# Row and column bidirectional selective scan, group norm, gating, blurred channel mix

A Trainium2 kernel in raw Bass, and a series of changes to it. Each change is traced through the code, then its result is given.

For each image the kernel runs 64 tiles of four sequences, first along rows and then along columns, and each tile is scanned in both directions in 16 units. PE computes projections and spreads `delta` and its product with `u` from `ring` into PSUM, where three bf16 parts add up to the float32 value. ACT takes the exponentials, VectorE forms the input products and runs the scan, GpSimd multiplies by `Cb`, and PE sums the states into `py` before the gate and output projection. `sp` copies `parts` in four 32-partition blocks into the two slots of `ring`, and counting semaphores order each hand-over between engines and DMAs. After both orientations, group norm, gating, a residual and a 3x3 average with a channel mix produce the stored image.

## The inputs

The reference program's inputs, by name, type and shape:

~~~text
x: float32 [8, 64, 128, 128]
L0_conv_row_in_w: float32 [256, 64]
L0_conv_row_conv_w: float32 [128, 1, 4]
L0_conv_row_conv_b: float32 [128]
L0_conv_row_xp_w: float32 [36, 128]
L0_conv_row_dt_w: float32 [128, 4]
L0_conv_row_dt_b: float32 [128]
L0_conv_row_A_log: float32 [128, 16]
L0_conv_row_D: float32 [128]
L0_conv_row_out_w: float32 [64, 128]
L0_conv_col_in_w: float32 [256, 64]
L0_conv_col_conv_w: float32 [128, 1, 4]
L0_conv_col_conv_b: float32 [128]
L0_conv_col_xp_w: float32 [36, 128]
L0_conv_col_dt_w: float32 [128, 4]
L0_conv_col_dt_b: float32 [128]
L0_conv_col_A_log: float32 [128, 16]
L0_conv_col_D: float32 [128]
L0_conv_col_out_w: float32 [64, 128]
L0_conv_gn_w: float32 [64]
L0_conv_gn_b: float32 [64]
L1_conv_conv_w: float32 [64, 64]
L1_conv_conv_b: float32 [64]
~~~

## The kernel

This version passes the check below.

~~~python
from contextlib import ExitStack
import concourse.bass as bass
from concourse import mybir
ALU = mybir.AluOpType
ACT = mybir.ActivationFunctionType
F32 = mybir.dt.float32
BF16 = mybir.dt.bfloat16
P = 128
TAPS = 4
STATES = 16
SEQS = 4
UNITS = 16
SUMS = UNITS // 2
BC_SLOTS = (10, 12, 13, 14)
SILU_FLOOR = -44.0
GN_GROUPS = 4
GN_EPS = 1e-5
def unit_parts(unit):
    return (unit // 2) % 2, unit // 4, (2 * (unit % 2), 2 * (unit % 2) + 1)
def build(nc, x, inT, convT, xpT, xpdt, dtT, alog, chan, outT, gn, mixT, eye, sel, statesum, groupmean, out):
    B, C, H, W = x.shape
    DI = 2 * C
    L = W
    TOK = SEQS * L
    TILES = H // SEQS
    PER_IMAGE = 2 * TILES
    HALF = H // 2
    PIX = HALF * W
    S = W + TAPS - 1
    PAD = TAPS - 1
    XP = (H + 2 * PAD) * S + PAD
    GW = W + 2
    GR = HALF + 2
    HS_AT = GR * GW
    assert H == W == P and DI == P and HS_AT + GR * W <= XP
    with ExitStack() as ctx:
        def sb(name, shape, dt=F32):
            return ctx.enter_context(nc.sbuf_tensor(name, shape, dt))
        def sem(name):
            return ctx.enter_context(nc.semaphore(name))
        xp = sb("xp", [P, XP])
        xrec = sb("xrec", [P, PIX])
        u = sb("u", [P, 2, TOK])
        delta = sb("delta", [P, 2, TOK])
        parts = sb("parts", [P, 3, 2, 2 * TOK], BF16)
        ring = sb("ring", [3 * 32, 2, 2, 2 * TOK], BF16)
        Bb = sb("Bb", [P, 2, 2, TOK])
        Cb = sb("Cb", [P, 2, 2, TOK])
        tmp0 = sb("tmp0", [P, 2, TOK])
        tmp1 = sb("tmp1", [P, 2, TOK])
        tmp2 = sb("tmp2", [P, 2, TOK])
        decay = sb("decay", [P, 2, 2, SEQS, L])
        hid = sb("hid", [P, 2, 2, TOK])
        hc = sb("hc", [P, 4, 2, TOK])
        zs = sb("zs", [P, 2, TOK])
        yg = sb("yg", [P, TOK])
        conv_w = sb("conv_w", [P, 2, 4, P])
        z_w = sb("z_w", [P, 2, P])
        dt_w = sb("dt_w", [P, 2, P])
        B_w = sb("B_w", [P, 2, P])
        C_w = sb("C_w", [P, 2, P])
        D_w = sb("D_w", [P, 2, P])
        out_w = sb("out_w", [P, 2, C])
        A_s = sb("A_s", [P, 2, STATES])
        chan_s = sb("chan_s", [P, 2, 3])
        gn_s = sb("gn_s", [P, 3])
        sel_s = sb("sel_s", [3 * 32, 4, P], BF16)
        sum_s = sb("sum_s", [P, 4, 32])
        mean_s = sb("mean_s", [P, P])
        mix_s = sb("mix_s", [P, P])
        stats = sb("stats", [P, PIX // 512, 6])
        st = sb("st", [P, 16])
        pd = ctx.enter_context(nc.psum_tensor("pd", [P, 2, 2, 512], F32))
        pu = ctx.enter_context(nc.psum_tensor("pu", [P, 2, 512], F32))
        py = ctx.enter_context(nc.psum_tensor("py", [P, 512], F32))
        pre = ctx.enter_context(nc.psum_tensor("pre", [P, 512], F32))
        loaded = sem("weights_loaded")
        w_dve = sem("weights_made")
        w_exp = sem("a_exp_done")
        w_pe = sem("dt_product_ready")
        x_loaded = sem("x_loaded")
        pads_ready = sem("pads_ready")
        delta_ready = sem("delta_ready")
        du_ready = sem("du_ready")
        hc_used = sem("hc_used")
        conv_ready = sem("conv_ready")
        z_ready = sem("z_ready")
        dpre_ready = sem("dpre_ready")
        bc_ready = sem("bc_ready")
        out_ready = sem("out_ready")
        skip_done = sem("skip_done")
        ring_loaded = [[sem(f"ring_loaded_{t}_{k}") for k in range(2)] for t in ("delta", "du")]
        exp_done = sem("exp_done")
        silu_step = sem("silu_step")
        z_step = sem("z_step")
        dpre_read = sem("dpre_read")
        sp_step = sem("sp_step")
        split_step = sem("split_step")
        bc_read = sem("bc_read")
        mulb_done = sem("mulb_done")
        scan_done = sem("scan_done")
        conv_read = sem("conv_read")
        z_read = sem("z_read")
        u_ready = sem("u_ready")
        zs_ready = sem("zs_ready")
        gate_done = sem("gate_done")
        corr_done = sem("corr_done")
        log_done = sem("log_done")
        delta_made = sem("delta_made")
        du_made = sem("du_made")
        drest_done = sem("drest_done")
        dparts_ready = sem("dparts_ready")
        xrec_done = sem("xrec_done")
        mulc_done = sem("mulc_done")
        urest_done = sem("urest_done")
        uparts_ready = sem("uparts_ready")
        g_loaded = sem("g_loaded")
        stat_done = sem("stat_done")
        gm_ready = sem("gm_ready")
        rstd_step = sem("rstd_step")
        norm_done = sem("norm_done")
        floor_done = sem("floor_done")
        gate_step = sem("gate_step")
        act_done = sem("act_done")
        g_done = sem("g_done")
        halo_loaded = sem("halo_loaded")
        edge_done = sem("edge_done")
        rows_step = sem("rows_step")
        rows_done = sem("rows_done")
        mix_ready = sem("mix_ready")
        final_done = sem("final_done")
        stored = sem("stored")
        ST = 1088
        def scratch(o, at, n):
            return xrec[:, o * ST + at:o * ST + at + n]
        in_t = [scratch(o, 0, 256) for o in range(2)]
        cw_t = [scratch(o, 256, 512) for o in range(2)]
        xp_t = [scratch(o, 768, 36) for o in range(2)]
        al_t = [scratch(o, 804, 16) for o in range(2)]
        xd_t = [scratch(o, 820, P) for o in range(2)]
        dt_t = [scratch(o, 948, P) for o in range(2)]
        eye_t = xrec[:, 2 * ST:2 * ST + P]
        mix_t = xrec[:, 2 * ST + P:2 * ST + 2 * P]
        sel_t = xrec[0:3 * 32, 2 * ST + 2 * P:2 * ST + 6 * P]
        def window(o, i, odd, shift):
            if o == 0:
                at = (i * SEQS + (HALF if odd else 0) + PAD) * S + PAD + shift
                return xp[:, bass.ds(at, SEQS * S)].rearrange("p (s w) -> p s w", w=S)[:, :, 0:L]
            at = i * 2 * SEQS + (SEQS if odd else 0) + PAD + (PAD + shift) * S
            return xp[:, bass.ds(at, L * S)].rearrange("p (t w) -> p w t", w=S)[:, 0:SEQS, :]
        def tokens(ap, backward):
            a = ap.rearrange("p (s t) -> p s t", s=SEQS)
            return a[:, :, L - 1::-1] if backward else a
        g_all = xp[:, 0:GR * GW].rearrange("p (r w) -> p r w", w=GW)
        rows_all = xp[:, HS_AT:HS_AT + GR * W].rearrange("p (r w) -> p r w", w=W)
        sig_all = xp[:, HS_AT:HS_AT + PIX]
        CH = PIX // 8
        CR = CH // W
        def chunk(ap, c):
            return ap[:, c * CH:(c + 1) * CH]
        def g_chunk(c):
            return g_all[:, 1 + c * CR:1 + (c + 1) * CR, 1:1 + W]
        def phases(eng, start, body, flush):
            with eng.Fori(0, B) as b:
                for o in range(2):
                    n0 = b * PER_IMAGE + o * TILES
                    start(b, o, n0)
                    body(o, 0, n0, 0, True, False)
                    with eng.Fori(0, TILES // 2 - 1) as k:
                        body(o, k, n0 + 2 * k + 1, 1, False, False)
                        body(o, k + 1, n0 + 2 * k + 2, 0, False, False)
                    body(o, TILES // 2 - 1, n0 + TILES - 1, 1, False, True)
                    flush(b, o, n0 + TILES - 1)
                    if o == 1:
                        yield b
        block = ctx.enter_context(nc.Block())
        @block.sync
        def _(sp):
            for o in range(2):
                for h in range(2):
                    sp.dma_start(in_t[o][C * h:C * h + C, :], inT[o]).then_inc(loaded, 16)
                sp.dma_start(cw_t[o], convT[o].partition_broadcast(P)).then_inc(loaded, 16)
                sp.dma_start(xp_t[o], xpT[o]).then_inc(loaded, 16)
                sp.dma_start(al_t[o], alog[o]).then_inc(loaded, 16)
                sp.dma_start(xd_t[o][0:4, :], xpdt[o]).then_inc(loaded, 16)
                sp.dma_start(dt_t[o][0:4, :], dtT[o]).then_inc(loaded, 16)
                sp.dma_start(chan_s[:, o, :], chan[o]).then_inc(loaded, 16)
                sp.dma_start(out_w[:, o, :], outT[o]).then_inc(loaded, 16)
            for h in range(2):
                sp.dma_start(gn_s[C * h:C * h + C, :], gn).then_inc(loaded, 16)
                sp.dma_start(mix_t[C * h:C * h + C, 0:C], mixT).then_inc(loaded, 16)
            sp.dma_start(eye_t, eye).then_inc(loaded, 16)
            sp.dma_start(sel_t, sel).then_inc(loaded, 16)
            sp.dma_start(sum_s[:].rearrange("p j m -> p (j m)"), statesum).then_inc(loaded, 16)
            sp.dma_start(mean_s[:], groupmean).then_inc(loaded, 16)
            def interior(lo, shift):
                at = PAD * S + PAD - shift
                a = xp[lo:lo + C, at:at + H * S].rearrange("p (r w) -> p r w", w=S)
                return a[:, :, 0:W]
            def load_ring(n, first):
                for j in range(4):
                    if j > (1 if first else 0):
                        sp.wait_ge(du_ready, n * UNITS + 4 * j - 4)
                    for t in range(2):
                        if j == 0:
                            sp.wait_ge((dparts_ready, uparts_ready)[t], n + 1)
                        for k in range(3):
                            sp.dma_start(ring[32 * k:32 * k + 32, j % 2, t, :],
                                         parts[32 * j:32 * j + 32, k, t, :]).then_inc(ring_loaded[t][j % 2], 16)
            def tiles(n0):
                load_ring(n0, True)
                with sp.Fori(1, TILES) as i:
                    load_ring(n0 + i, False)
            with sp.Fori(0, B) as b:
                image = x[bass.ds(b, 1)].rearrange("a c h w -> (a c) h w")
                pads = sp.snap(b * 2 + 1)
                sp.wait_ge(final_done, b * 16)
                sp.wait_ge(pads_ready, pads)
                sp.dma_start(interior(0, 0), image).then_inc(x_loaded, 16)
                sp.dma_start(interior(C, 1), image).then_inc(x_loaded, 16)
                tiles(b * PER_IMAGE)
                sp.wait_ge(z_ready, b * PER_IMAGE + TILES)
                sp.dma_start(interior(C, S), image).then_inc(x_loaded, 16)
                tiles(b * PER_IMAGE + TILES)
                sp.wait_ge(z_ready, b * PER_IMAGE + PER_IMAGE)
                for h in range(2):
                    sp.dma_start(g_all[C * h:C * h + C, 1:1 + HALF, 1:1 + W],
                                 image[:, HALF * h:HALF * h + HALF, :]).then_inc(g_loaded, 16)
                sp.wait_ge(g_done, b * 8 + 8)
                sp.dma_start(g_all[0:C, GR - 1, 1:1 + W], g_all[C:P, 1, 1:1 + W]).then_inc(halo_loaded, 16)
                sp.dma_start(g_all[C:P, 0, 1:1 + W], g_all[0:C, GR - 2, 1:1 + W]).then_inc(halo_loaded, 16)
                result = out[bass.ds(b, 1)].rearrange("a c h w -> (a c) (h w)")
                for c in range(4):
                    sp.wait_ge(final_done, b * 16 + 4 * c + 4)
                    for h in range(2):
                        sp.dma_start(result[:, h * PIX + c * (PIX // 4):h * PIX + (c + 1) * (PIX // 4)],
                                     xrec[C * h:C * h + C, c * (PIX // 4):(c + 1) * (PIX // 4)]
                                     ).then_inc(stored, 16)
            sp.wait_ge(stored, B * 128)
        N_LOADS = 2 * 9 + 4 + 4
        @block.tensor
        def _(pe):
            pe.wait_ge(loaded, 16 * N_LOADS)
            for o in range(2):
                if o == 1:
                    pe.wait_ge(w_dve, 1)
                pe.matmul(pre[:, 0:P], xd_t[o][0:4, :], dt_t[o][0:4, :], start=True, stop=True).then_inc(w_pe, 1)
            pe.wait_ge(w_dve, 3)
            def conv(o, i, odd, m, direction):
                w = conv_w[:, o, 2 * direction:2 * direction + 2, :]
                first, second = ((-3, -1), (0, 2))[direction]
                pe.matmul(pre[:, :], w[:, 0, :], window(o, i, odd, first), start=True, stop=False)
                pe.matmul(pre[:, :], w[:, 1, :], window(o, i, odd, second),
                          start=False, stop=True).then_inc(conv_ready, 1)
            def fill_z(o, i, odd, m):
                pe.wait_ge(conv_read, m * 2 + 2)
                pe.matmul(pre[:, :], z_w[:, o, :], window(o, i, odd, 0), start=True, stop=True).then_inc(z_ready, 1)
            def fill_dpre(o, m, direction):
                if direction:
                    pe.wait_ge(dpre_read, m * 2 + 1)
                pe.matmul(pre[:, :], dt_w[:, o, :], u[:, direction, :],
                          start=True, stop=True).then_inc(dpre_ready, 1)
            def fill_bc(o, m, k):
                if k == 0:
                    pe.wait_ge(dpre_read, m * 2 + 2)
                else:
                    pe.wait_ge(bc_read, m * 4 + k)
                pe.matmul(pre[:, :], (B_w, C_w)[k // 2][:, o, :], u[:, k % 2, :],
                          start=True, stop=True).then_inc(bc_ready, 1)
            def spread_one(n, unit, tensor, banks, ready):
                d, j, quads = unit_parts(unit)
                if unit % 4 == 0:
                    pe.wait_ge(ring_loaded[tensor][j % 2], n * 96 + 48 * (j // 2) + 48)
                for k, q in enumerate(quads):
                    mm = pe.matmul(banks[:, k, :], sel_s[:, q, :], ring[:, j % 2, tensor, d * TOK:(d + 1) * TOK],
                                   start=True, stop=True)
                mm.then_inc(ready, 1)
            def spread(n, unit, with_delta, with_du, first):
                if with_delta:
                    if not (first and unit < 2):
                        pe.wait_ge(exp_done, n * UNITS + unit - 1)
                    spread_one(n, unit, 0, pd[:, unit % 2], delta_ready)
                if with_du:
                    if not (first and unit == 1):
                        pe.wait_ge(mulb_done, n * UNITS + unit - 1)
                    if unit == 0:
                        spread_one(n - 1, UNITS - 1, 1, pu, du_ready)
                    else:
                        spread_one(n, unit - 1, 1, pu, du_ready)
            def state_sum(n, c):
                d, j = c % 2, c // 2
                pe.wait_ge(mulc_done, n * UNITS + 2 * c + 2)
                for q in range(4):
                    mm = pe.matmul(py[32 * q:32 * q + 32, :], sum_s[:, j, :],
                                   tokens(hc[:, (2 * c + q // 2) % 4, q % 2, :], d),
                                   start=False, stop=(c == SUMS - 1), skip_group_check=True)
                mm.then_inc(hc_used, 1)
            def skip_term(o, n, first):
                if not first:
                    pe.wait_ge(gate_done, n)
                pe.matmul(py[:, :], D_w[:, o, :], u[:, 0, :], start=True, stop=False, skip_group_check=True)
                pe.matmul(py[:, :], D_w[:, o, :], tokens(u[:, 1, :], 1), start=False, stop=False,
                          skip_group_check=True).then_inc(skip_done, 1)
            def fill_out(o, m, odd):
                pe.wait_ge(gate_done, m + 1)
                if o == 0:
                    pe.matmul(pre[C * odd:C * odd + C, :], out_w[:, o, :], yg[:, :],
                              start=True, stop=True).then_inc(out_ready, 1)
                else:
                    v = yg[:, :].rearrange("p (s t) -> p s t", s=SEQS)
                    for h in range(2):
                        mm = pe.matmul(pre[C * h:C * h + C, 0:SEQS * HALF], out_w[:, o, :],
                                       v[:, :, HALF * h:HALF * h + HALF], start=True, stop=True)
                    mm.then_inc(out_ready, 1)
            def start(b, o, n0):
                pe.wait_ge(x_loaded, b * 48 + (32 if o == 0 else 48))
                pe.wait_ge(pads_ready, b * 2 + o + 1)
                pe.wait_ge(xrec_done, n0)
                conv(o, 0, 0, n0, 0)
                pe.wait_ge(conv_read, n0 * 2 + 1)
                conv(o, 0, 0, n0, 1)
                fill_z(o, 0, 0, n0)
                pe.wait_ge(z_read, n0 + 1)
                pe.wait_ge(u_ready, n0 + 1)
                for d in range(2):
                    fill_dpre(o, n0, d)
                for k in range(4):
                    fill_bc(o, n0, k)
            def body(o, k, n, par, first, last):
                m, mpar, mi = n + 1, 1 - par, (k + 1 if par else k)
                for s in range(UNITS):
                    spread(n, s, True, not (first and s == 0), first)
                    if not first:
                        if s == 1:
                            state_sum(n - 1, SUMS - 2)
                        if s == 3:
                            state_sum(n - 1, SUMS - 1)
                        if s == 6:
                            if last:
                                pe.wait_ge(bc_read, n * 4 + 4)
                            else:
                                pe.wait_ge(z_read, m + 1)
                            fill_out(o, n - 1, 1 - par)
                    if not last:
                        if s == 0:
                            pe.wait_ge(bc_read, n * 4 + 4)
                            conv(o, mi, mpar, m, 0)
                        if s == 2:
                            pe.wait_ge(conv_read, m * 2 + 1)
                            conv(o, mi, mpar, m, 1)
                        if s == 4:
                            fill_z(o, mi, mpar, m)
                        if s == 7:
                            if first:
                                pe.wait_ge(z_read, m + 1)
                            else:
                                pe.wait_ge(xrec_done, n)
                            pe.wait_ge(u_ready, m + 1)
                            fill_dpre(o, m, 0)
                        if s == 8:
                            fill_dpre(o, m, 1)
                        if s in BC_SLOTS:
                            fill_bc(o, m, BC_SLOTS.index(s))
                    if s == 5:
                        skip_term(o, n, first)
                    if s % 2 and s >= 5:
                        state_sum(n, (s - 5) // 2)
            def flush(b, o, n):
                spread(n + 1, 0, False, True, False)
                state_sum(n, SUMS - 2)
                state_sum(n, SUMS - 1)
                pe.wait_ge(xrec_done, n)
                fill_out(o, n, 1)
            for b in phases(pe, start, body, flush):
                pe.wait_ge(stat_done, b * 10 + 3)
                pe.matmul(pre[:, 0:2], mean_s[:], st[:, 0:2], start=True, stop=True).then_inc(gm_ready, 1)
                for c in range(PIX // 512):
                    if c % 4 == 0:
                        pe.wait_ge(rows_done, b * 4 + c // 4 + 1)
                    if c >= 4:
                        pe.wait_ge(final_done, b * 16 + c - 3)
                    for r in range(3):
                        mm = pe.matmul(pd[:, (c // 2) % 2, c % 2, :], mix_s[:],
                                       rows_all[:, SEQS * c + r:SEQS * c + r + SEQS, :],
                                       start=(r == 0), stop=(r == 2))
                    mm.then_inc(mix_ready, 1)
        @block.scalar
        def _(act):
            act.preload_act_table_set("natural_log_exp_and_others")
            act.wait_ge(loaded, 16 * N_LOADS)
            for o in range(2):
                act.activation(A_s[:, o, :], al_t[o], ACT.Exp).then_inc(w_exp, 1)
            act.wait_ge(w_dve, 3)
            def exps(o, n, unit, first):
                _, j, quads = unit_parts(unit)
                act.wait_ge(delta_ready, n * UNITS + unit + 1)
                if not (first and unit < 2):
                    act.wait_ge(scan_done, n * UNITS + unit - 1)
                for k, q in enumerate(quads):
                    v = pd[:, unit % 2, k, :].rearrange("p (s t) -> p s t", s=SEQS)
                    ins = act.activation(decay[:, unit % 2, k, :, 1:L], v[:, :, 1:L], ACT.Exp,
                                         scale=A_s[:, o, 4 * j + q:4 * j + q + 1])
                ins.then_inc(exp_done, 1)
            def silu_sigmoid(m, step):
                t0, t1 = tmp0[:].rearrange("p d t -> p (d t)"), tmp1[:].rearrange("p d t -> p (d t)")
                if step == 0:
                    act.wait_ge(conv_read, m * 2 + 2)
                    act.activation(t1, t0, ACT.Exp, scale=-1.0).then_inc(silu_step, 1)
                elif step == 1:
                    act.wait_ge(silu_step, m * 3 + 1)
                    act.activation(t1, t1, ACT.Ln, bias=1.0).then_inc(silu_step, 1)
                else:
                    act.wait_ge(silu_step, m * 3 + 2)
                    act.activation(t1, t1, ACT.Exp, scale=-1.0).then_inc(silu_step, 1)
            def z_sigmoid(m, step):
                zin, zout = tmp2[:, 0, :], tmp2[:, 1, :]
                if step == 0:
                    act.wait_ge(z_read, m + 1)
                    act.activation(zout, zin, ACT.Exp, scale=-1.0).then_inc(z_step, 1)
                elif step == 1:
                    act.wait_ge(z_step, m * 3 + 1)
                    act.activation(zout, zout, ACT.Ln, bias=1.0).then_inc(z_step, 1)
                else:
                    act.wait_ge(z_step, m * 3 + 2)
                    act.activation(zout, zout, ACT.Exp, scale=-1.0).then_inc(z_step, 1)
            def read_dpre(o, m, d):
                act.wait_ge(dpre_ready, m * 2 + d + 1)
                act.activation(tmp0[:, d, :], pre[:, :], ACT.Abs, bias=chan_s[:, o, 1:2])
                act.activation(delta[:, d, :], pre[:, :], ACT.Relu, bias=chan_s[:, o, 1:2]).then_inc(dpre_read, 1)
            def softplus(m, step):
                t0, t1, t2 = (t[:].rearrange("p d t -> p (d t)") for t in (tmp0, tmp1, tmp2))
                if step == 0:
                    act.wait_ge(dpre_read, m * 2 + 2)
                    act.activation(t0, t0, ACT.Exp, scale=-1.0).then_inc(sp_step, 1)
                elif step == 1:
                    act.wait_ge(sp_step, m * 3 + 1)
                    act.activation(t1, t0, ACT.Ln, bias=1.0).then_inc(sp_step, 1)
                else:
                    act.wait_ge(zs_ready, m + 1)
                    act.activation(t2, t0, ACT.Identity, bias=1.0).then_inc(sp_step, 1)
            def split(m, step):
                part, tensor = divmod(step, 2)
                if step == 0:
                    for t in range(2):
                        for k in range(2):
                            act.wait_ge(ring_loaded[t][k], m * 96)
                    act.wait_ge(delta_made, m + 1)
                elif step == 1:
                    act.wait_ge(du_made, m + 1)
                else:
                    act.wait_ge((drest_done, urest_done)[tensor], m + 1)
                whole = ((delta, tmp1), (tmp2, tmp0))[part][tensor]
                act.activation(parts[:, part, tensor, :], whole[:].rearrange("p d t -> p (d t)"),
                               ACT.Copy).then_inc(split_step, 1)
            def read_bc(m, par, k):
                act.wait_ge(bc_ready, m * 4 + k + 1)
                act.activation((Bb, Cb)[k // 2][:, par, k % 2, :], pre[:, :], ACT.Copy).then_inc(bc_read, 1)
            def start(b, o, n0):
                act.wait_ge(xrec_done, n0)
                for step in range(3):
                    silu_sigmoid(n0, step)
                for step in range(3):
                    z_sigmoid(n0, step)
                for d in range(2):
                    read_dpre(o, n0, d)
                for step in range(3):
                    softplus(n0, step)
                for step in range(4):
                    split(n0, step)
                for k in range(4):
                    read_bc(n0, 0, k)
            def body(o, k, n, par, first, last):
                m, mpar = n + 1, 1 - par
                for s in range(UNITS):
                    exps(o, n, s, first)
                    if last:
                        continue
                    if 3 <= s <= 5:
                        silu_sigmoid(m, s - 3)
                    if s == 6:
                        z_sigmoid(m, 0)
                        z_sigmoid(m, 1)
                    if s == 7:
                        z_sigmoid(m, 2)
                        read_dpre(o, m, 0)
                    if s == 8:
                        read_dpre(o, m, 1)
                        softplus(m, 0)
                    if s == 9:
                        softplus(m, 1)
                        softplus(m, 2)
                    if s == 12:
                        split(m, 0)
                        split(m, 1)
                    if s == 13:
                        split(m, 2)
                    if s == 14:
                        split(m, 3)
                    if s in BC_SLOTS:
                        read_bc(m, mpar, BC_SLOTS.index(s))
            for b in phases(act, start, body, lambda b, o, n: None):
                act.wait_ge(stat_done, b * 10 + 7)
                act.activation(st[:, 6:7], st[:, 5:6], ACT.Ln).then_inc(rstd_step, 1)
                act.wait_ge(rstd_step, b * 2 + 1)
                act.activation(st[:, 7:8], st[:, 6:7], ACT.Exp, scale=-0.5).then_inc(rstd_step, 1)
                act.wait_ge(stat_done, b * 10 + 10)
                for c in range(8):
                    act.activation(chunk(xrec, c), chunk(xrec, c), ACT.Identity, bias=st[:, 10:11],
                                   scale=st[:, 8:9]).then_inc(norm_done, 1)
                for c in range(8):
                    t = chunk(sig_all, c)
                    act.wait_ge(floor_done, b * 8 + c + 1)
                    act.activation(t, chunk(xrec, c), ACT.Exp, scale=-1.0).then_inc(gate_step, 1)
                    act.wait_ge(gate_step, b * 24 + 3 * c + 1)
                    act.activation(t, t, ACT.Ln, bias=1.0).then_inc(gate_step, 1)
                    act.wait_ge(gate_step, b * 24 + 3 * c + 2)
                    act.activation(t, t, ACT.Exp, scale=-1.0).then_inc(gate_step, 1)
        @block.vector
        def _(dve):
            dve.memset(decay[:], 0.0)
            dve.memset(z_w[:], 0.0)
            dve.memset(mix_s[:], 0.0).then_inc(edge_done, 1)
            dve.wait_ge(edge_done, 1)
            dve.wait_ge(loaded, 16 * N_LOADS)
            for o in range(2):
                for m, (lower, upper) in enumerate(((0, 1), (2, 3), (3, 2), (1, 0))):
                    for h, tap in ((0, lower), (1, upper)):
                        r = slice(C * h, C * h + C)
                        dve.tensor_tensor(conv_w[r, o, m, :], in_t[o][r, 0:P], cw_t[o][r, tap * P:tap * P + P], ALU.mult)
                dve.tensor_copy(z_w[0:C, o, :], in_t[o][0:C, P:2 * P])
                for w, at in ((B_w, 4), (C_w, 4 + STATES)):
                    dve.tensor_copy(w[:, o, :].rearrange("p (c n) -> p c n", n=STATES),
                                    xp_t[o][:, at:at + STATES].unsqueeze(1).to_broadcast([P, P // STATES, STATES]))
                dve.tensor_scalar(D_w[:, o, :], eye_t, chan_s[:, o, 2:3], None, ALU.mult)
                dve.tensor_scalar(out_w[:, o, :], out_w[:, o, :], 0.25, None, ALU.mult)
                dve.wait_ge(w_exp, o + 1)
                dve.tensor_scalar(A_s[:, o, :], A_s[:, o, :], -1.0, None, ALU.mult)
                dve.wait_ge(w_pe, o + 1)
                dve.tensor_copy(dt_w[:, o, :], pre[:, 0:P]).then_inc(w_dve, 1)
            dve.tensor_copy(sel_s[:].rearrange("p j m -> p (j m)"), sel_t)
            for h in range(2):
                r = slice(C * h, C * h + C)
                ins = dve.tensor_scalar(mix_s[r, C * h:C * h + C], mix_t[r, 0:C], 1.0 / 9.0, None, ALU.mult)
            ins.then_inc(w_dve, 1)
            dve.wait_ge(w_dve, 3)
            def mulb(n, par, unit, first):
                d = unit_parts(unit)[0]
                if unit == 0:
                    dve.wait_ge(bc_read, n * 4 + 4)
                dve.wait_ge(du_ready, n * UNITS + unit + 1)
                if not (first and unit < 2):
                    dve.wait_ge(mulc_done, n * UNITS + unit - 1)
                dve.tensor_tensor(hid[:, unit % 2, :, :], pu[:, :, :],
                                  Bb[:, par, d, :].unsqueeze(1).to_broadcast([P, 2, TOK]), ALU.mult).then_inc(mulb_done, 1)
            def scan(n, unit):
                dve.wait_ge(exp_done, n * UNITS + unit + 1)
                dve.wait_ge(mulb_done, n * UNITS + unit + 1)
                h = hid[:, unit % 2, :, :].rearrange("p g t -> p (g t)")
                dve.tensor_tensor_scan(h, decay[:, unit % 2].rearrange("p g s t -> p (g s t)"), h, 0.0,
                                       ALU.mult, ALU.add).then_inc(scan_done, 1)
            def read_conv(o, m, d):
                dve.wait_ge(conv_ready, m * 2 + d + 1)
                dve.wait_ge(uparts_ready, m)
                dve.tensor_scalar(tokens(tmp0[:, d, :], 0), tokens(pre[:, :], d), chan_s[:, o, 0:1], SILU_FLOOR, ALU.add,
                                  ALU.max).then_inc(conv_read, 1)
            def read_z(m):
                dve.wait_ge(z_ready, m + 1)
                dve.tensor_scalar(tmp2[:, 0, :], pre[:, :], SILU_FLOOR, None, ALU.max).then_inc(z_read, 1)
            def silu_u(m):
                dve.wait_ge(silu_step, m * 3 + 3)
                dve.wait_ge(skip_done, m)
                dve.tensor_tensor(u[:], tmp0[:], tmp1[:], ALU.mult).then_inc(u_ready, 1)
            def silu_z(m, par):
                dve.wait_ge(z_step, m * 3 + 3)
                dve.tensor_tensor(zs[:, par, :], tmp2[:, 0, :], tmp2[:, 1, :], ALU.mult).then_inc(zs_ready, 1)
            def gate(m, par):
                dve.wait_ge(hc_used, m * SUMS + SUMS)
                dve.wait_ge(zs_ready, m + 1)
                dve.tensor_tensor(yg[:, :], py[:, :], zs[:, par, :], ALU.mult).then_inc(gate_done, 1)
            def correction(m):
                dve.wait_ge(sp_step, m * 3 + 3)
                dve.scalar_tensor_tensor(tmp2[:], tmp2[:], -1.0, tmp0[:], ALU.add, ALU.subtract).then_inc(corr_done, 1)
            def log1p(m):
                dve.wait_ge(corr_done, m + 1)
                dve.tensor_tensor(tmp1[:], tmp1[:], tmp2[:], ALU.subtract).then_inc(log_done, 1)
            def make_delta(m):
                dve.wait_ge(log_done, m + 1)
                dve.tensor_tensor(delta[:], delta[:], tmp1[:], ALU.add).then_inc(delta_made, 1)
            def make_du(m):
                dve.wait_ge(delta_made, m + 1)
                dve.tensor_tensor(tmp1[:], delta[:], u[:], ALU.mult).then_inc(du_made, 1)
            def delta_rest(m):
                dve.wait_ge(split_step, m * 4 + 1)
                dve.tensor_tensor(tmp2[:], delta[:], parts[:, 0, 0, :].rearrange("p (d t) -> p d t", d=2),
                                  ALU.subtract).then_inc(drest_done, 1)
            def delta_last(m):
                dve.wait_ge(split_step, m * 4 + 3)
                dve.tensor_tensor(parts[:, 2, 0, :].rearrange("p (d t) -> p d t", d=2), tmp2[:],
                                  parts[:, 1, 0, :].rearrange("p (d t) -> p d t", d=2),
                                  ALU.subtract).then_inc(dparts_ready, 1)
            def read_out(o, m, i, odd):
                dve.wait_ge(out_ready, m + 1)
                if o == 0:
                    dve.tensor_copy(xrec[C * odd:C * odd + C, bass.ds(i * TOK, TOK)],
                                    pre[C * odd:C * odd + C, :]).then_inc(xrec_done, 1)
                else:
                    at = i * 2 * SEQS + (SEQS if odd else 0)
                    v = xrec[:].rearrange("p (r w) -> p r w", w=W)[:, :, bass.ds(at, SEQS)]
                    dve.tensor_tensor(v, v, pre[:, 0:SEQS * HALF].rearrange("p (s r) -> p r s", s=SEQS),
                                      ALU.add).then_inc(xrec_done, 1)
            def start(b, o, n0):
                if o == 0:
                    dve.wait_ge(final_done, b * 16)
                    for h in range(2):
                        r = slice(C * h, C * h + C)
                        dve.memset(xp[r, 0:PAD * S + PAD - h], 0.0)
                        at = (PAD + 1) * S - h
                        dve.memset(xp[r, at:at + (H - 1) * S].rearrange("p (r w) -> p r w", w=S)[:, :, 0:PAD], 0.0)
                        ins = dve.memset(xp[r, (H + PAD) * S - h:XP], 0.0)
                    ins.then_inc(pads_ready, 1)
                else:
                    dve.wait_ge(z_ready, b * PER_IMAGE + TILES)
                    dve.memset(xp[C:P, (H + PAD - 1) * S:(H + PAD) * S], 0.0).then_inc(pads_ready, 1)
                if o == 0:
                    dve.wait_ge(stored, b * 128)
                else:
                    dve.wait_ge(xrec_done, n0)
                read_conv(o, n0, 0)
                read_conv(o, n0, 1)
                read_z(n0)
                silu_u(n0)
                silu_z(n0, 0)
                for step in (correction, log1p, make_delta, make_du, delta_rest, delta_last):
                    step(n0)
            def body(o, k, n, par, first, last):
                m, mpar = n + 1, 1 - par
                for s in range(UNITS):
                    mulb(n, par, s, first)
                    if not last:
                        if s == 0:
                            read_conv(o, m, 0)
                        if s == 2:
                            read_conv(o, m, 1)
                        if s == 4:
                            read_z(m)
                        if s == 5:
                            silu_u(m)
                        if s == 8:
                            silu_z(m, mpar)
                        if s == 10:
                            correction(m)
                        if s == 11:
                            make_delta(m)
                        if s == 12:
                            delta_rest(m)
                    if not first:
                        if s == 3:
                            gate(n - 1, mpar)
                        if s == 6:
                            read_out(o, n - 1, k if par else k - 1, mpar)
                    scan(n, s)
                    if not last:
                        if s == 10:
                            log1p(m)
                        if s == 11:
                            make_du(m)
                        if s == 13:
                            delta_last(m)
            def flush(b, o, n):
                gate(n, 1)
                read_out(o, n, TILES // 2 - 1, 1)
            for b in phases(dve, start, body, flush):
                dve.wait_ge(xrec_done, b * PER_IMAGE + PER_IMAGE)
                for c in range(PIX // 512):
                    ins = dve.bn_stats(stats[:, c, :], xrec[:, c * 512:(c + 1) * 512])
                ins.then_inc(stat_done, 1)
                dve.wait_ge(stat_done, b * 10 + 1)
                dve.memset(st[:, 12:13], 0.0)
                dve.bn_aggr(st[:, 2:4], stats[:]).then_inc(stat_done, 1)
                dve.wait_ge(stat_done, b * 10 + 2)
                dve.tensor_copy(st[:, 0:1], st[:, 2:3])
                dve.scalar_tensor_tensor(st[:, 1:2], st[:, 2:3], st[:, 2:3], st[:, 3:4], ALU.mult,
                                         ALU.add).then_inc(stat_done, 1)
                dve.wait_ge(gm_ready, b + 1)
                dve.tensor_copy(st[:, 2:4], pre[:, 0:2]).then_inc(stat_done, 1)
                dve.wait_ge(stat_done, b * 10 + 4)
                dve.tensor_tensor(st[:, 4:5], st[:, 2:3], st[:, 2:3], ALU.mult).then_inc(stat_done, 1)
                dve.wait_ge(stat_done, b * 10 + 5)
                dve.tensor_tensor(st[:, 11:12], st[:, 3:4], st[:, 4:5], ALU.subtract).then_inc(stat_done, 1)
                dve.wait_ge(stat_done, b * 10 + 6)
                dve.tensor_scalar(st[:, 5:6], st[:, 11:12], 0.0, GN_EPS, ALU.max, ALU.add).then_inc(stat_done, 1)
                dve.wait_ge(rstd_step, b * 2 + 2)
                dve.tensor_tensor(st[:, 8:9], st[:, 7:8], gn_s[:, 0:1], ALU.mult).then_inc(stat_done, 1)
                dve.wait_ge(stat_done, b * 10 + 8)
                dve.tensor_tensor(st[:, 9:10], st[:, 2:3], st[:, 8:9], ALU.mult).then_inc(stat_done, 1)
                dve.wait_ge(stat_done, b * 10 + 9)
                dve.tensor_tensor(st[:, 10:11], gn_s[:, 1:2], st[:, 9:10], ALU.subtract).then_inc(stat_done, 1)
                for c in range(8):
                    dve.wait_ge(norm_done, b * 8 + c + 1)
                    dve.tensor_scalar(chunk(xrec, c), chunk(xrec, c), SILU_FLOOR, None, ALU.max).then_inc(floor_done, 1)
                dve.wait_ge(g_loaded, b * 32 + 32)
                for c in range(8):
                    dve.wait_ge(act_done, b * 8 + c + 1)
                    dve.tensor_tensor(g_chunk(c), g_chunk(c), chunk(xrec, c).rearrange("p (r w) -> p r w", w=W),
                                      ALU.add).then_inc(g_done, 1)
                dve.wait_ge(g_done, b * 8 + 8)
                e0 = 1 + b * 4
                dve.tensor_tensor(g_all[0:C, 0, 1:1 + W], g_all[0:C, 1, 1:1 + W], g_all[0:C, 2, 1:1 + W], ALU.add)
                dve.tensor_tensor(g_all[C:P, GR - 1, 1:1 + W], g_all[C:P, GR - 2, 1:1 + W],
                                  g_all[C:P, GR - 3, 1:1 + W], ALU.add).then_inc(edge_done, 1)
                dve.wait_ge(edge_done, e0 + 1)
                dve.tensor_scalar(g_all[0:C, 0, 1:1 + W], g_all[0:C, 0, 1:1 + W], 0.5, None, ALU.mult)
                dve.tensor_scalar(g_all[C:P, GR - 1, 1:1 + W], g_all[C:P, GR - 1, 1:1 + W], 0.5, None,
                                  ALU.mult).then_inc(edge_done, 1)
                dve.wait_ge(edge_done, e0 + 2)
                dve.wait_ge(halo_loaded, b * 32 + 32)
                dve.tensor_tensor(g_all[:, :, 0], g_all[:, :, 1], g_all[:, :, 2], ALU.add)
                dve.tensor_tensor(g_all[:, :, GW - 1], g_all[:, :, GW - 2], g_all[:, :, GW - 3],
                                  ALU.add).then_inc(edge_done, 1)
                dve.wait_ge(edge_done, e0 + 3)
                dve.tensor_scalar(g_all[:, :, 0], g_all[:, :, 0], 0.5, None, ALU.mult)
                dve.tensor_scalar(g_all[:, :, GW - 1], g_all[:, :, GW - 1], 0.5, None, ALU.mult).then_inc(edge_done, 1)
                dve.wait_ge(edge_done, e0 + 4)
                for c in range(4):
                    r0, r1 = (0 if c == 0 else 16 * c + 2), 16 * c + 18
                    dve.tensor_tensor(rows_all[:, r0:r1, :], g_all[:, r0:r1, 0:W], g_all[:, r0:r1, 1:1 + W],
                                      ALU.add).then_inc(rows_step, 1)
                    dve.wait_ge(rows_step, b * 4 + c + 1)
                    dve.tensor_tensor(rows_all[:, r0:r1, :], rows_all[:, r0:r1, :], g_all[:, r0:r1, 2:2 + W],
                                      ALU.add).then_inc(rows_done, 1)
                for c in range(PIX // 512):
                    dve.wait_ge(mix_ready, b * 16 + c + 1)
                    dve.scalar_tensor_tensor(
                        xrec[:, c * 512:(c + 1) * 512].rearrange("p (r w) -> p r w", w=W),
                        pd[:, (c // 2) % 2, c % 2, :].rearrange("p (r w) -> p r w", w=W), gn_s[:, 2:3],
                        g_all[:, 1 + SEQS * c:1 + SEQS * c + SEQS, 1:1 + W], ALU.add, ALU.add).then_inc(final_done, 1)
        @block.gpsimd
        def _(pool):
            def mulc(n, par, unit, first):
                d = unit_parts(unit)[0]
                if unit == 0:
                    pool.wait_ge(bc_read, n * 4 + 4)
                pool.wait_ge(scan_done, n * UNITS + unit + 1)
                if not (first and unit < 4):
                    pool.wait_ge(hc_used, n * SUMS + (unit - 4) // 2 + 1)
                pool.tensor_tensor(hc[:, unit % 4], hid[:, unit % 2, :, :],
                                   Cb[:, par, d, :].unsqueeze(1).to_broadcast([P, 2, TOK]), ALU.mult).then_inc(mulc_done, 1)
            def du_rest(m):
                pool.wait_ge(split_step, m * 4 + 2)
                pool.tensor_tensor(tmp0[:], tmp1[:], parts[:, 0, 1, :].rearrange("p (d t) -> p d t", d=2),
                                   ALU.subtract).then_inc(urest_done, 1)
            def du_last(m):
                pool.wait_ge(split_step, m * 4 + 4)
                pool.tensor_tensor(parts[:, 2, 1, :].rearrange("p (d t) -> p d t", d=2), tmp0[:],
                                   parts[:, 1, 1, :].rearrange("p (d t) -> p d t", d=2),
                                   ALU.subtract).then_inc(uparts_ready, 1)
            def start(b, o, n0):
                du_rest(n0)
                du_last(n0)
            def body(o, k, n, par, first, last):
                for s in range(UNITS):
                    mulc(n, par, s, first)
                    if not last:
                        if s == 11:
                            du_rest(n + 1)
                        if s == 12:
                            du_last(n + 1)
            for b in phases(pool, start, body, lambda b, o, n: None):
                for c in range(8):
                    pool.wait_ge(gate_step, b * 24 + 3 * c + 3)
                    pool.tensor_tensor(chunk(xrec, c), chunk(xrec, c), chunk(sig_all, c), ALU.mult).then_inc(act_done, 1)
def kernel(**inputs):
    import numpy as np
    import concourse.bacc as bacc
    from concourse.bass_utils import run_bass_kernel_spmd
    a = {k: np.asarray(v) for k, v in inputs.items()}
    def both(name, lay):
        return np.stack([lay(a[f"L0_conv_{o}_{name}"]) for o in ("row", "col")])
    di = a["L0_conv_row_D"].shape[0]
    c = a["x"].shape[1]
    p = np.arange(P)
    rows, m = np.arange(3 * 32), np.arange(P)
    sel = np.zeros((3 * 32, 4, P), np.float32)
    for q in range(4):
        sel[:, q, :] = (rows % 32)[:, None] == (8 * q + m // STATES)[None, :]
    statesum = np.zeros((P, 4, 32), np.float32)
    for j in range(4):
        statesum[:, j, :] = (8 * j + p // STATES)[:, None] == np.arange(32)[None, :]
    place = np.arange(di).reshape(4, 4, 8).transpose(1, 0, 2).reshape(-1)
    size = c // GN_GROUPS
    groupmean = ((p[:, None] % c) // size == (p[None, :] % c) // size).astype(np.float32) / (2 * size)
    ins = {
        "x": a["x"],
        "inT": both("in_w", lambda w: np.concatenate([w[:di], w[di:][place]]).T),
        "convT": both("conv_w", lambda w: w.reshape(di, TAPS).T.reshape(-1)),
        "xpT": both("xp_w", lambda w: w.T),
        "xpdt": both("xp_w", lambda w: w[:w.shape[0] - 2 * STATES]),
        "dtT": both("dt_w", lambda w: w.T),
        "alog": both("A_log", lambda w: w.reshape(-1, P).T),
        "chan": np.stack([both("conv_b", lambda w: w), both("dt_b", lambda w: w), both("D", lambda w: w)], -1),
        "outT": both("out_w", lambda w: w.T[place]),
        "gn": np.stack([a["L0_conv_gn_w"], a["L0_conv_gn_b"], a["L1_conv_conv_b"]], -1),
        "mixT": a["L1_conv_conv_w"].T,
        "eye": np.eye(P, dtype=np.float32)[place],
        "sel": sel.reshape(3 * 32, -1),
        "statesum": statesum.reshape(P, -1),
        "groupmean": groupmean,
    }
    nc = bacc.Bacc("TRN2", target_bir_lowering=False, num_devices=1)
    arrays, args = {}, []
    for name, v in ins.items():
        v = np.ascontiguousarray(v)
        arrays[f"in_{name}_dram"] = v
        args.append(nc.dram_tensor(f"in_{name}_dram", v.shape, mybir.dt.from_np(v.dtype), kind="ExternalInput").ap())
    args.append(nc.dram_tensor("out_dram", a["x"].shape, F32, kind="ExternalOutput").ap())
    build(nc, *args)
    r = run_bass_kernel_spmd(nc, [arrays], core_ids=[0])
    return r.results[0]["out_dram"]
~~~

## The check

Each version is built for the chip and then run in the instruction-level simulator with its race detector on. The run must end, and the outputs must be finite and agree with the reference within bounds. A version can fail by a data race (a PSUM bank conflict among them), a semaphore race, a deadlock, NaN or inf, wrong values, a read of memory that it has not written, or a refusal by the build. The simulator fills memory that was never written with NaN and refuses most reads of bytes that still belong to an earlier tile.

## Change 1, to the kernel above

This one passes the check and is taken as given; some later changes start from it.

~~~diff
--- before.py
+++ after.py
@@ -213,9 +213,8 @@
                     load_ring(n0 + i, False)
             with sp.Fori(0, B) as b:
                 image = x[bass.ds(b, 1)].rearrange("a c h w -> (a c) h w")
-                pads = sp.snap(b * 2 + 1)
                 sp.wait_ge(final_done, b * 16)
-                sp.wait_ge(pads_ready, pads)
+                sp.wait_ge(pads_ready, b * 2 + 1)
                 sp.dma_start(interior(0, 0), image).then_inc(x_loaded, 16)
                 sp.dma_start(interior(C, 1), image).then_inc(x_loaded, 16)
                 tiles(b * PER_IMAGE)
@@ -675,7 +674,6 @@
                     ins = dve.bn_stats(stats[:, c, :], xrec[:, c * 512:(c + 1) * 512])
                 ins.then_inc(stat_done, 1)
                 dve.wait_ge(stat_done, b * 10 + 1)
-                dve.memset(st[:, 12:13], 0.0)
                 dve.bn_aggr(st[:, 2:4], stats[:]).then_inc(stat_done, 1)
                 dve.wait_ge(stat_done, b * 10 + 2)
                 dve.tensor_copy(st[:, 0:1], st[:, 2:3])
~~~

## Change 2, on top of change 1

~~~diff
--- before.py
+++ after.py
@@ -89,7 +89,7 @@
         bc_ready = sem("bc_ready")
         out_ready = sem("out_ready")
         skip_done = sem("skip_done")
-        ring_loaded = [[sem(f"ring_loaded_{t}_{k}") for k in range(2)] for t in ("delta", "du")]
+        ring_loaded = [[sem(f"ring_loaded_{t}_{k}") for k in range(3)] for t in ("delta", "du")]
         exp_done = sem("exp_done")
         silu_step = sem("silu_step")
         z_step = sem("z_step")
@@ -199,14 +199,14 @@
                 return a[:, :, 0:W]
             def load_ring(n, first):
                 for j in range(4):
-                    if j > (1 if first else 0):
+                    if not (first and j < 2):
                         sp.wait_ge(du_ready, n * UNITS + 4 * j - 4)
                     for t in range(2):
                         if j == 0:
                             sp.wait_ge((dparts_ready, uparts_ready)[t], n + 1)
                         for k in range(3):
                             sp.dma_start(ring[32 * k:32 * k + 32, j % 2, t, :],
-                                         parts[32 * j:32 * j + 32, k, t, :]).then_inc(ring_loaded[t][j % 2], 16)
+                                         parts[32 * j:32 * j + 32, k, t, :]).then_inc(ring_loaded[t][k], 16)
             def tiles(n0):
                 load_ring(n0, True)
                 with sp.Fori(1, TILES) as i:
@@ -269,7 +269,8 @@
             def spread_one(n, unit, tensor, banks, ready):
                 d, j, quads = unit_parts(unit)
                 if unit % 4 == 0:
-                    pe.wait_ge(ring_loaded[tensor][j % 2], n * 96 + 48 * (j // 2) + 48)
+                    for k in range(3):
+                        pe.wait_ge(ring_loaded[tensor][k], n * 64 + 16 * j + 16)
                 for k, q in enumerate(quads):
                     mm = pe.matmul(banks[:, k, :], sel_s[:, q, :], ring[:, j % 2, tensor, d * TOK:(d + 1) * TOK],
                                    start=True, stop=True)
@@ -441,8 +442,8 @@
                 part, tensor = divmod(step, 2)
                 if step == 0:
                     for t in range(2):
-                        for k in range(2):
-                            act.wait_ge(ring_loaded[t][k], m * 96)
+                        for k in range(3):
+                            act.wait_ge(ring_loaded[t][k], m * 64)
                     act.wait_ge(delta_made, m + 1)
                 elif step == 1:
                     act.wait_ge(du_made, m + 1)
~~~

The change indexes the `ring_loaded` semaphores by part `k` instead of slot `j % 2`, adjusts their waits, and makes non-first tiles wait on `du_ready` at `j == 0`. Two things are to be checked: whether the added `du_ready` wait can always be met, and whether each `ring_loaded` threshold proves that block `j` has landed while other blocks' loads may be in flight.

In a non-first tile the `j == 0` wait asks for `n * 16 - 4`, which du unit 11 of tile `n - 1` reaches. PE issues that unit at `s == 12` from block 2, and that step's delta unit needs block 3. `sp` issued both in the preceding `load_ring` call, so this wait can be met.

In the first tile `not (first and j < 2)` is false for `j` 0 and 1, so `sp` issues blocks 0 and 1 with no wait on PE between them. Delta part 0 of each adds 16 to the same `ring_loaded[0][0]`. Before unit 0 PE waits there for `n * 64 + 16 * j + 16`, which is 16 when `n` and `j` are 0.

The Trainium skill, "DMA: Bandwidth & Descriptors", states that up to 16 engines each add 1 and finish independently, so two DMAs in flight on one semaphore can fill a count together. Nine increments from block 0 and seven from block 1 make 16. PE would then read `ring[:, 0, 0, ...]` while seven engines' share of block 0 has not landed. The wait is a semaphore race.

Verdict: it fails with a semaphore race.

Result: the version failed with a semaphore race.

~~~text
SemaphoreRace: PE (I-403) waits for semaphore $115 ring_loaded_delta_0 >= 16, which can be met by SP (I-102) (incremented it to 16) and also by SP (I-109) (incremented it to 32): on hardware the wait may pass after either.
~~~

## Change 3, on top of change 1

~~~diff
--- before.py
+++ after.py
@@ -89,7 +89,7 @@
         bc_ready = sem("bc_ready")
         out_ready = sem("out_ready")
         skip_done = sem("skip_done")
-        ring_loaded = [[sem(f"ring_loaded_{t}_{k}") for k in range(2)] for t in ("delta", "du")]
+        ring_loaded = [[sem(f"ring_loaded_{t}_{k}") for k in range(3)] for t in ("delta", "du")]
         exp_done = sem("exp_done")
         silu_step = sem("silu_step")
         z_step = sem("z_step")
@@ -199,14 +199,15 @@
                 return a[:, :, 0:W]
             def load_ring(n, first):
                 for j in range(4):
-                    if j > (1 if first else 0):
+                    if not (first and j < 2):
                         sp.wait_ge(du_ready, n * UNITS + 4 * j - 4)
                     for t in range(2):
                         if j == 0:
                             sp.wait_ge((dparts_ready, uparts_ready)[t], n + 1)
                         for k in range(3):
-                            sp.dma_start(ring[32 * k:32 * k + 32, j % 2, t, :],
-                                         parts[32 * j:32 * j + 32, k, t, :]).then_inc(ring_loaded[t][j % 2], 16)
+                            src = parts[:, k, t, :].rearrange("(q j c) x -> j q c x", q=4, j=4)[j]
+                            dst = ring[32 * k:32 * k + 32, j % 2, t, :]
+                            sp.dma_start(dst, src).then_inc(ring_loaded[t][k], 16)
             def tiles(n0):
                 load_ring(n0, True)
                 with sp.Fori(1, TILES) as i:
@@ -269,7 +270,8 @@
             def spread_one(n, unit, tensor, banks, ready):
                 d, j, quads = unit_parts(unit)
                 if unit % 4 == 0:
-                    pe.wait_ge(ring_loaded[tensor][j % 2], n * 96 + 48 * (j // 2) + 48)
+                    for k in range(3):
+                        pe.wait_ge(ring_loaded[tensor][k], n * 64 + 16 * j + 16)
                 for k, q in enumerate(quads):
                     mm = pe.matmul(banks[:, k, :], sel_s[:, q, :], ring[:, j % 2, tensor, d * TOK:(d + 1) * TOK],
                                    start=True, stop=True)
@@ -398,7 +400,7 @@
                 for k, q in enumerate(quads):
                     v = pd[:, unit % 2, k, :].rearrange("p (s t) -> p s t", s=SEQS)
                     ins = act.activation(decay[:, unit % 2, k, :, 1:L], v[:, :, 1:L], ACT.Exp,
-                                         scale=A_s[:, o, 4 * j + q:4 * j + q + 1])
+                                         scale=A_s[:, o, 4 * q + j:4 * q + j + 1])
                 ins.then_inc(exp_done, 1)
             def silu_sigmoid(m, step):
                 t0, t1 = tmp0[:].rearrange("p d t -> p (d t)"), tmp1[:].rearrange("p d t -> p (d t)")
@@ -441,8 +443,8 @@
                 part, tensor = divmod(step, 2)
                 if step == 0:
                     for t in range(2):
-                        for k in range(2):
-                            act.wait_ge(ring_loaded[t][k], m * 96)
+                        for k in range(3):
+                            act.wait_ge(ring_loaded[t][k], m * 64)
                     act.wait_ge(delta_made, m + 1)
                 elif step == 1:
                     act.wait_ge(du_made, m + 1)
@@ -784,22 +786,21 @@
     statesum = np.zeros((P, 4, 32), np.float32)
     for j in range(4):
         statesum[:, j, :] = (8 * j + p // STATES)[:, None] == np.arange(32)[None, :]
-    place = np.arange(di).reshape(4, 4, 8).transpose(1, 0, 2).reshape(-1)
     size = c // GN_GROUPS
     groupmean = ((p[:, None] % c) // size == (p[None, :] % c) // size).astype(np.float32) / (2 * size)
     ins = {
         "x": a["x"],
-        "inT": both("in_w", lambda w: np.concatenate([w[:di], w[di:][place]]).T),
+        "inT": both("in_w", lambda w: w.T),
         "convT": both("conv_w", lambda w: w.reshape(di, TAPS).T.reshape(-1)),
         "xpT": both("xp_w", lambda w: w.T),
         "xpdt": both("xp_w", lambda w: w[:w.shape[0] - 2 * STATES]),
         "dtT": both("dt_w", lambda w: w.T),
         "alog": both("A_log", lambda w: w.reshape(-1, P).T),
         "chan": np.stack([both("conv_b", lambda w: w), both("dt_b", lambda w: w), both("D", lambda w: w)], -1),
-        "outT": both("out_w", lambda w: w.T[place]),
+        "outT": both("out_w", lambda w: w.T),
         "gn": np.stack([a["L0_conv_gn_w"], a["L0_conv_gn_b"], a["L1_conv_conv_b"]], -1),
         "mixT": a["L1_conv_conv_w"].T,
-        "eye": np.eye(P, dtype=np.float32)[place],
+        "eye": np.eye(P, dtype=np.float32),
         "sel": sel.reshape(3 * 32, -1),
         "statesum": statesum.reshape(P, -1),
         "groupmean": groupmean,
~~~

The change gathers each `ring` block from four strided groups of `parts` rows, drops the `place` permutation, reindexes `A_s`, and counts `ring_loaded` by part. Two things are to be checked: whether the `src` pattern delivers the channels that `A_s` and `py` then assume, and whether a `ring_loaded` count identifies block `j` while another block's load is in flight.

`parts` is an SBUF tensor whose first axis is the 128 partitions. The pattern `"(q j c) x -> j q c x"` with `q=4, j=4` cuts that axis into 4, 4 and 8 and moves `j` to the front. By arithmetic, ring row `8q + c` would hold channel `32q + 8j + c`, column `4 * q + j` of `A_s` belongs to those channels, and `state_sum` puts them in `py` row `32q + 8j + c`: one natural order.

After `[j]`, however, the view keeps `q`, stepping 32 partitions, and `c`, stepping one. The Trainium skill, "DMA: Bandwidth & Descriptors", states that a DMA takes the partition of an SBUF access pattern from dim 0 only, so a view with two partition-stepping axes cannot describe this copy. The build stops at this `rearrange`, which splits and reorders the partition axis, in the first `load_ring` call of `tiles`.

The count by part is a second fault: blocks 0 and 1 of the first tile both add 16 to `ring_loaded[t][k]` with no wait on PE between, so PE's wait for 16 can be filled by both. It needs a running program, so the refusal is met first.

Verdict: the build refuses it.

Result: the version was refused by the build.

~~~text
AssertionError: Cannot rearrange SBTensorHandle or PSumTensorHandle across different partitions
  line 177, in build: @block.sync
  line 221, in _: tiles(b * PER_IMAGE)
  line 212, in tiles: load_ring(n0, True)
  line 208, in load_ring: src = parts[:, k, t, :].rearrange("(q j c) x -> j q c x", q=4, j=4)[j]
~~~

## Change 4, to the kernel above

~~~diff
--- before.py
+++ after.py
@@ -199,7 +199,7 @@
                 return a[:, :, 0:W]
             def load_ring(n, first):
                 for j in range(4):
-                    if j > (1 if first else 0):
+                    if not (first and j < 2):
                         sp.wait_ge(du_ready, n * UNITS + 4 * j - 4)
                     for t in range(2):
                         if j == 0:
@@ -675,7 +675,6 @@
                     ins = dve.bn_stats(stats[:, c, :], xrec[:, c * 512:(c + 1) * 512])
                 ins.then_inc(stat_done, 1)
                 dve.wait_ge(stat_done, b * 10 + 1)
-                dve.memset(st[:, 12:13], 0.0)
                 dve.bn_aggr(st[:, 2:4], stats[:]).then_inc(stat_done, 1)
                 dve.wait_ge(stat_done, b * 10 + 2)
                 dve.tensor_copy(st[:, 0:1], st[:, 2:3])
~~~

The change makes `load_ring` wait on `du_ready` at `j == 0` in non-first tiles and removes the memset of `st[:, 12:13]`. Two things are to be checked: whether `du_ready` can reach `n * UNITS - 4` before any load of tile `n` is issued, and whether `bn_aggr` stays ordered after the `bn_stats` writes to `stats` without the memset.

In a tile after the first, `sp` now waits at `j == 0` for `du_ready` to reach `n * 16 - 4`, the count left by du unit 11 of tile `n - 1`. That unit reads block 2 of tile `n - 1`, and PE's step `s == 12` also needs block 3 for its delta; `sp` issued both earlier. The next wait, on `dparts_ready` for `n + 1`, is raised by `delta_last` at `s == 13`. VectorE reaches that behind `mulb` of unit 13, which has waited for `(n - 1) * 16 + 14`. The added count is thus already implied by a wait that stands there, and no load of tile `n` feeds it.

`bn_stats` runs 16 times over `xrec`, and the sixteenth raises `stat_done` from `b * 10` to `b * 10 + 1`. `bn_aggr` stands behind the wait for that value. The first fifteen `bn_stats` stand before the sixteenth in VectorE's in-order queue, so the wait on its increment covers their writes too. The memset wrote column 12 and carried no increment; the remaining operands of `st` span columns 0 to 11, and the image still makes ten increments.

Verdict: it passes the check.

Result: the version passed the check.
